# A change to a kernel

A Trainium2 kernel in Tile. Each change is traced through the code before it is run; then its result is given, and at the end why.

## The inputs

From the reference program:

~~~python
kernel_name = 'mk_cond_resid_d2_seqx_r8_4ef627'
~~~

The reference program's inputs, by name, type and shape:

~~~text
x: float32 [64, 32, 512]
itok_B_0_15: int32 [64]
itok_Bx16_0_63: int32 [64, 16]
itok_B_207_1644: int32 [64]
L0_cond_weights: float32 [16, 32, 32]
L1_cond_Wq: float32 [4096, 512]
L1_cond_Wk: float32 [1024, 512]
L1_cond_Wv: float32 [1024, 512]
L1_cond_Wo: float32 [512, 4096]
L1_cond_q_norm_w: float32 [128]
L1_cond_k_norm_w: float32 [128]
L1_cond_k_cache: float32 [64, 32, 8, 128]
L1_cond_v_cache: float32 [64, 32, 8, 128]
~~~

## The kernel

This version passes the check below.

~~~python
import math
from contextlib import ExitStack
import numpy as np
import concourse.bass as bass
import concourse.tile as tile
from concourse import mybir
from concourse.masks import make_identity
from concourse._compat import with_exitstack
F32 = mybir.dt.float32
I32 = mybir.dt.int32
AF = mybir.ActivationFunctionType
ALU = mybir.AluOpType
AX = mybir.AxisListType
PSUM = bass.MemoryType.PSUM
DRAM = bass.MemoryType.DRAM
P = 128
B, S, HID = 64, 32, 512
D, HQ, HK = 128, 32, 8
REP = HQ // HK
PAGES, PSIZE, NPP = 64, 32, 16
L = NPP * PSIZE
LK = L + S
NCOND = 16
BT = P // S
NT = B // BT
NHH = 2
GH = HK // NHH
QH = GH * REP
KC = HID // P
VC = L // P
THETA = 10000.0
EPS = 1e-6
SCALE = 1.0 / math.sqrt(D)
NEG = -1e30
PSLOT = P // PSIZE
TWO_PI = 2.0 * math.pi
C1 = 6.28125
C2 = float((np.float32(TWO_PI - C1).view(np.uint32) & np.uint32(0xFFFFF000)).view(np.float32))
C3 = TWO_PI - C1 - C2
ROUND = 12582912.0
PI_IN = 3.1415925
ZROW = PAGES * PSIZE
DIRECT = 2 * BT
PIECES = PAGES * PSIZE // P
WARM = 24
TRIG = 2
DEN_LOW, DEN_HIGH = 1e-15, 1e15
@with_exitstack
def cond_resid_paged_attention_kernel(
    ctx: ExitStack,
    tc: tile.TileContext,
    x: bass.AP,
    cond: bass.AP,
    lens: bass.AP,
    lens_row: bass.AP,
    pages: bass.AP,
    pages_v: bass.AP,
    w_cond: bass.AP,
    wq: bass.AP,
    wk: bass.AP,
    wv: bass.AP,
    wo: bass.AP,
    qn_w: bass.AP,
    kn_w: bass.AP,
    kt: bass.AP,
    vc: bass.AP,
    inv_freq: bass.AP,
    out: bass.AP,
):
    nc = tc.nc
    HD = D // 2
    const = ctx.enter_context(tc.tile_pool(name="const", bufs=1))
    dram = ctx.enter_context(tc.tile_pool(name="dram", bufs=1, space=DRAM))
    whole = ExitStack()
    whole.enter_context(tc.manual_schedule(engines={mybir.EngineType.SP}))
    opening = ExitStack()
    opening.enter_context(tc.manual_schedule())
    cond_sb = const.tile([P, NT], I32, tag="cond", name="cond_sb")
    nc.sync.dma_start(cond_sb, cond)
    lens_sb = const.tile([P, NT], I32, tag="lens", name="lens_sb")
    nc.scalar.dma_start(lens_sb, lens)
    freq = const.tile([P, HD], F32, tag="freq", name="freq")
    nc.scalar.dma_start(freq, inv_freq.partition_broadcast(P))
    norm_w = {}
    for name, src in (("q", qn_w), ("k", kn_w)):
        norm_w[name] = const.tile([P, D], F32, tag=f"norm_{name}", name=f"norm_{name}")
        nc.scalar.dma_start(norm_w[name], src.partition_broadcast(P))
    pages_sb = const.tile([B, NPP], I32, tag="pages", name="pages_sb")
    nc.scalar.dma_start(pages_sb, pages)
    lens_all_i = const.tile([P, B], I32, tag="lens_all_i", name="lens_all_i")
    nc.scalar.dma_start(lens_all_i, lens_row.partition_broadcast(P))
    part_i = const.tile([P, 1], I32, tag="part_i", name="part_i")
    nc.gpsimd.iota(part_i, pattern=[[0, 1]], base=0, channel_multiplier=1)
    ident = const.tile([P, P], F32, tag="ident", name="ident")
    make_identity(nc, ident)
    row_i = const.tile([P, 1], I32, tag="row_i", name="row_i")
    nc.vector.tensor_scalar(row_i, part_i, S - 1, None, ALU.bitwise_and)
    row = const.tile([P, 1], F32, tag="row", name="row")
    nc.vector.tensor_copy(row, row_i)
    cond_idx = const.tile([P, NT], I32, tag="cond_idx", name="cond_idx")
    nc.vector.tensor_scalar(cond_idx, cond_sb, float(S), row, ALU.mult, ALU.add)
    part = const.tile([P, 1], F32, tag="part", name="part")
    nc.vector.tensor_copy(part, part_i)
    v_idx = const.tile([P, B, VC], I32, tag="v_idx", name="v_idx")
    valid = const.tile([P, DIRECT, VC], F32, tag="valid", name="valid")
    v_row = const.tile([P, DIRECT * VC], I32, tag="v_row", name="v_row")
    pos = const.tile([P, NT], F32, tag="pos", name="pos")
    lens_all = const.tile([P, B], F32, tag="lens_all", name="lens_all")
    cos = const.tile([P, NT, HD], F32, tag="cos", name="cos")
    sin = const.tile([P, NT, HD], F32, tag="sin", name="sin")
    half_pi = const.tile([P, 1], F32, tag="half_pi", name="half_pi")
    minus_half = const.tile([P, GH], F32, tag="minus_half", name="minus_half")
    rden = const.tile([P, NHH * NT * BT, GH], F32, tag="rden", name="rden")
    key_no = {}
    def positions():
        nc.vector.memset(half_pi, math.pi / 2)
        nc.vector.memset(minus_half, -0.5)
        nc.vector.tensor_copy(pos, lens_sb)
        nc.vector.tensor_scalar(pos, pos, row, None, ALU.add)
    def angles(t0, tmp):
        t1 = t0 + TRIG
        n = TRIG * HD
        ang, turns, red = (tmp[:, i, :] for i in range(3))
        nc.vector.tensor_tensor(
            ang.rearrange("p (t f) -> p t f", f=HD),
            freq.unsqueeze(1).to_broadcast([P, TRIG, HD]),
            pos[:, t0:t1].unsqueeze(2).to_broadcast([P, TRIG, HD]),
            ALU.mult,
        )
        nc.vector.tensor_scalar(turns, ang, 1.0 / TWO_PI, ROUND, ALU.mult, ALU.add)
        nc.vector.tensor_scalar(turns, turns, ROUND, None, ALU.subtract)
        nc.vector.scalar_tensor_tensor(red, turns, -C1, ang, ALU.mult, ALU.add)
        nc.vector.scalar_tensor_tensor(red, turns, -C2, red, ALU.mult, ALU.add)
        nc.vector.scalar_tensor_tensor(red, turns, -C3, red, ALU.mult, ALU.add)
        nc.vector.tensor_scalar(red, red, PI_IN, -PI_IN, ALU.min, ALU.max)
        nc.scalar.activation(sin[:, t0:t1, :].rearrange("p t f -> p (t f)"), red, AF.Sin)
        nc.scalar.activation(turns, red, AF.Abs)
        nc.scalar.activation(
            cos[:, t0:t1, :].rearrange("p t f -> p (t f)"),
            turns,
            AF.Sin,
            bias=half_pi,
            scale=-1.0,
        )
    def keys_there(to, n):
        for c in range(VC):
            nc.vector.tensor_scalar(to[:, :, c], lens_all[:, 0:n], key_no[c], None, ALU.is_gt)
    def cached_rows(pages_at):
        row2 = const.tile([P, 1], F32, tag="row2", name="row2")
        nc.vector.tensor_scalar(row2, row, float(NHH), None, ALU.mult)
        nc.vector.tensor_scalar(
            v_row,
            pages_at[:, 0 : DIRECT * VC],
            float(PSIZE * NHH),
            row2,
            ALU.mult,
            ALU.add,
        )
        nc.vector.tensor_copy(lens_all, lens_all_i)
        for c in range(VC):
            key_no[c] = const.tile([P, 1], F32, tag=f"key{c}", name=f"key{c}")
            nc.vector.tensor_scalar_add(key_no[c], part, float(c * P))
        keys_there(valid, DIRECT)
    def table_rows(pages_at, there, at):
        keys_there(there.rearrange("p (b c) -> p b c", c=VC), B)
        past = const.tile([P, 1], F32, tag="past", name="past")
        nc.vector.tensor_scalar_add(past, row, -float(ZROW))
        nc.vector.tensor_scalar(at, pages_at, float(PSIZE), past, ALU.mult, ALU.add)
        nc.vector.tensor_tensor(at, at, there, ALU.mult)
        nc.vector.tensor_scalar_add(
            v_idx.rearrange("p b c -> p (b c)"), at, float(ZROW)
        )
    x1t_d = [
        dram.tile([P, KC * P], F32, tag=f"x1t_d{t}", name=f"x1t_d{t}") for t in range(NT)
    ]
    v_tab = [
        dram.tile([ZROW + 1, GH * (D + 1)], F32, tag=f"v_tab{hh}", name=f"v_tab{hh}")
        for hh in range(NHH)
    ]
    acc_d = [dram.tile([P, HID], F32, tag=f"acc_d{t}", name=f"acc_d{t}") for t in range(NT)]
    def run(exact):
        with ExitStack() as pools:
            steps_of(exact, pools)
    def steps_of(exact, pools):
        def pool(name, bufs, **kw):
            return pools.enter_context(
                tc.tile_pool(name=f"{name}_{int(exact)}", bufs=bufs, **kw)
            )
        wpool = pool("weights", 1)
        kv = pool("kv", 1 if exact else 2)
        act = pool("act", 2)
        work = pool("work", 2)
        small = pool("small", 4)
        if exact:
            ps_s = pool("ps_s", 1, space=PSUM)
            ps_t = pool("ps_t", 2, space=PSUM)
            ps_o = pool("ps_o", 2, space=PSUM)
            ps_p = pool("ps_p", 2, space=PSUM)
        else:
            ps_s = pool("ps_s", 2, space=PSUM)
            ps_o = pool("ps_o", 2, space=PSUM)
            ps_p = pool("ps_p", BT, space=PSUM)
        uid = f"x{int(exact)}"
        v_bufs = [
            wpool.tile([P, VC, GH, D + 1], F32, tag=f"v{i}", name=f"v{i}_{uid}")
            for i in range(2)
        ]
        vn_bufs = [
            wpool.tile([P, GH, D + 1], F32, tag=f"vn{i}", name=f"vn{i}_{uid}")
            for i in range(2)
        ]
        wt = {}
        def load_w(kind, hh, g=0):
            if kind == "q":
                src = wq[:, (hh * QH + g * REP) * D : (hh * QH + (g + 1) * REP) * D]
            elif kind == "o":
                src = wo[(hh * QH + g * REP) * D : (hh * QH + (g + 1) * REP) * D, :]
            else:
                src = (wk if kind == "k" else wv)[:, hh * GH * D : (hh + 1) * GH * D]
            t = wpool.tile(
                [P, 4, 512], F32, tag=f"w{kind}{g}", name=f"w{kind}{g}_{hh}_{uid}"
            )
            wt[kind, hh, g] = t
            if kind == "o" and not exact:
                src = src.rearrange("(h j p) e -> h p j e", h=REP, p=S)
                for h in range(REP):
                    nc.sync.dma_start(t[h * S : (h + 1) * S, :, :], src[h])
                return
            nc.sync.dma_start(t, src.rearrange("(c p) e -> p c e", p=P))
        def load_cond_weights(t):
            w_sel = work.tile([P, S], F32, tag="w_sel", name=f"w_sel_{t}_{uid}")
            nc.gpsimd.indirect_dma_start(
                out=w_sel,
                out_offset=None,
                in_=w_cond,
                in_offset=bass.IndirectOffsetOnAxis(ap=cond_idx[:, t : t + 1], axis=0),
            )
            return w_sel
        def load_x(t):
            xt = work.tile([P, HID], F32, tag="acc", name=f"xt_{t}_{uid}", bufs=3)
            nc.sync.dma_start(xt, x[t * P : (t + 1) * P, :])
            return xt, load_cond_weights(t)
        last_k = []
        def load_k(hh, b):
            k_raw = kv.tile([P, NPP, GH, PSIZE], F32, tag="k_t", name=f"k_t_{hh}_{b}_{uid}")
            with ExitStack() as order:
                if exact and last_k:
                    order.enter_context(tc.issue_after(last_k[0]))
                _, page = nc.values_load_multi_w_load_instructions(
                    pages_sb[b : b + 1, :],
                    engines=[mybir.EngineType.SP],
                    min_val=0,
                    max_val=PAGES - 1,
                    skip_runtime_bounds_check_because="a block table names pages of the cache",
                )
            for j in range(NPP):
                ins = nc.sync.dma_start(
                    k_raw[:, j, :, :].rearrange("p g r -> p (g r)"),
                    kt[hh, bass.ds(page[j], 1)].rearrange("o d e -> (o d) e"),
                )
            last_k[:] = [ins.ins]
            return k_raw
        def mask_v(b, c, raw):
            v_t, ok = v_bufs[b % 2], valid[:, b, c : c + 1]
            nc.vector.tensor_scalar(v_t[:, c, :, 0:D], raw, ok, None, ALU.mult)
            nc.vector.tensor_copy(v_t[:, c, :, D], ok.to_broadcast([P, GH]))
        def load_v(hh, b):
            v_t = v_bufs[b % 2]
            if not exact and not hh and b < DIRECT:
                if b < BT:
                    own = wpool.tile([P, VC, GH, D], F32, tag=f"wo{b}", name=f"raw_{b}")
                for c in range(VC):
                    if b < BT:
                        raw = own[:, c, :, :]
                    else:
                        raw = work.tile([P, GH, D], F32, tag="raw", name=f"raw_{b}_{c}")
                    nc.gpsimd.indirect_dma_start(
                        out=raw.rearrange("p g d -> p (g d)"),
                        out_offset=None,
                        in_=vc,
                        in_offset=bass.IndirectOffsetOnAxis(
                            ap=v_row[:, b * VC + c : b * VC + c + 1], axis=0
                        ),
                    )
                    if b:
                        mask_v(b, c, raw)
                return v_t if b else (v_t, own)
            for c in range(VC):
                nc.gpsimd.indirect_dma_start(
                    out=v_t[:, c, :, :].rearrange("p g d -> p (g d)"),
                    out_offset=None,
                    in_=v_tab[hh],
                    in_offset=bass.IndirectOffsetOnAxis(ap=v_idx[:, b, c : c + 1], axis=0),
                )
            return v_t
        staged = []
        def table_piece(hh, i):
            st = work.tile([P, GH, D + 1], F32, tag="raw", name=f"tab{hh}_{i}")
            nc.vector.memset(st[:, :, D : D + 1], 1.0)
            nc.sync.dma_start(
                st[:, :, 0:D],
                vc.rearrange("(p k h) (g d) -> h k p g d", p=P, h=NHH, g=GH)[hh, i],
            )
            staged.append((hh, i, st))
        def store_piece():
            hh, i, st = staged.pop()
            nc.sync.dma_start(
                v_tab[hh][0:ZROW, :].rearrange("(p k) e -> k p e", p=P)[i],
                st.rearrange("p g d -> p (g d)"),
            )
        def zero_row(hh):
            zeros = work.tile([1, GH * (D + 1)], F32, tag="raw", name=f"zeros{hh}")
            nc.vector.memset(zeros, 0.0)
            nc.sync.dma_start(v_tab[hh][ZROW : ZROW + 1, :], zeros)
        class Step:
            def __init__(self, n):
                self.n, self.hh, self.t = n, n // NT, n % NT
                self.name = f"{n}_{uid}"
                self.qt = {}
        def x1_a(st, mix=True):
            nonlocal x_next
            t = st.t
            if st.hh:
                st.acc = work.tile([P, HID], F32, tag="acc", name=f"acc_{st.name}", bufs=3)
                nc.sync.dma_start(st.acc, acc_d[t])
                st.x1t = work.tile([P, KC, P], F32, tag="x1t", name=f"x1t_{st.name}", bufs=1)
                nc.sync.dma_start(st.x1t.rearrange("p c q -> p (c q)"), x1t_d[t])
                return
            st.acc, w_sel = x_next
            st.bd = bd = work.tile([P, P], F32, tag="bd", name=f"bd_{st.name}")
            nc.gpsimd.memset(bd, 0.0)
            for i in range(BT):
                blk = slice(i * S, (i + 1) * S)
                nc.vector.tensor_copy(bd[blk, blk], w_sel[blk, :])
            if mix:
                x1_c(st)
            if t + 1 < NT and exact:
                x_next = load_x(t + 1)
        def x1_c(st):
            pm = ps_p.tile([P, 512], F32, tag="pp", name=f"pmix_{st.name}")
            nc.tensor.matmul(pm, st.bd, st.acc, start=True, stop=True)
            nc.vector.tensor_tensor(st.acc, pm, st.acc, ALU.add)
        def x1_b(st):
            if st.hh:
                return
            pm = ps_p.tile([P, KC, P], F32, tag="pp", name=f"px1t_{st.name}")
            for c in range(KC):
                nc.tensor.transpose(pm[:, c, :], st.acc[:, c * P : (c + 1) * P], ident)
            st.x1t = work.tile([P, KC, P], F32, tag="x1t", name=f"x1t_{st.name}", bufs=1)
            nc.scalar.copy(st.x1t, pm)
            nc.sync.dma_start(x1t_d[st.t], st.x1t.rearrange("p c q -> p (c q)"))
        def rot_tables(st):
            st.rot = {}
            c, s = cos[:, st.t, :], sin[:, st.t, :]
            for name, w in norm_w.items():
                cw = work.tile(
                    [P, 2, HD],
                    F32,
                    tag=f"cw_{name}",
                    name=f"cw_{name}_{st.name}",
                    bufs=1,
                )
                sw = work.tile(
                    [P, 2, HD],
                    F32,
                    tag=f"sw_{name}",
                    name=f"sw_{name}_{st.name}",
                    bufs=1,
                )
                w1, w2 = w[:, 0:HD], w[:, HD:D]
                nc.gpsimd.tensor_tensor(cw[:, 0, :], w1, c, ALU.mult)
                nc.gpsimd.tensor_tensor(cw[:, 1, :], w2, c, ALU.mult)
                nc.vector.scalar_tensor_tensor(
                    sw[:, 0, :], w2, -1.0, s, ALU.mult, ALU.mult
                )
                nc.gpsimd.tensor_tensor(sw[:, 1, :], w1, s, ALU.mult)
                st.rot[name] = cw, sw
        def project(st, w, name):
            pp = ps_p.tile([P, 512], F32, tag="pp", name=name)
            for c in range(KC):
                nc.tensor.matmul(
                    pp, st.x1t[:, c, :], w[:, c, :], start=(c == 0), stop=(c == KC - 1)
                )
            return pp
        def norm_rope(st, pp, name, kind):
            cw, sw = st.rot[kind]
            p4 = pp.rearrange("p (h e f) -> p h e f", h=4, e=2)
            sq = work.tile([P, 4, D], F32, tag="w2", name=f"sq_{name}", bufs=1)
            nc.scalar.activation(
                sq.rearrange("p h d -> p (h d)"), pp, AF.Square, scale=1.0 / math.sqrt(D)
            )
            ms = small.tile([P, 4], F32, tag="ms", name=f"ms_{name}")
            nc.vector.tensor_reduce(ms, sq, AX.X, ALU.add)
            nc.vector.tensor_scalar_add(ms, ms, EPS)
            rs = small.tile([P, 4], F32, tag="rs", name=f"rs_{name}")
            nc.gpsimd.tensor_tensor(rs, ms, minus_half, ALU.pow)
            r = work.tile([P, 4, 2, HD], F32, tag="w1", name=f"rope_{name}")
            u = work.tile([P, 4, 2, HD], F32, tag="w2", name=f"ropeu_{name}", bufs=1)
            nc.vector.tensor_tensor(
                r.rearrange("p h e f -> p h (e f)"),
                pp.rearrange("p (h d) -> p h d", h=4),
                cw.rearrange("p e f -> p (e f)").unsqueeze(1).to_broadcast([P, 4, D]),
                ALU.mult,
            )
            for e in range(2):
                nc.vector.tensor_tensor(
                    u[:, :, e, :],
                    p4[:, :, 1 - e, :],
                    sw[:, e, :].unsqueeze(1).to_broadcast([P, 4, HD]),
                    ALU.mult,
                )
            nc.vector.tensor_tensor(r, r, u, ALU.add)
            rd = r.rearrange("p h e f -> p h (e f)")
            nc.vector.tensor_tensor(
                rd, rd, rs.unsqueeze(2).to_broadcast([P, 4, D]), ALU.mult
            )
            return rd
        def transposed(rd, name):
            pt = ps_p.tile([P, 4, P], F32, tag="pp", name=f"pt_{name}")
            for h in range(4):
                nc.tensor.transpose(pt[:, h, :], rd[:, h, :], ident)
            return pt
        def k_a(st):
            if st.n or exact:
                rot_tables(st)
            name = f"k_{st.name}"
            pp = project(st, wt["k", st.hh, 0], f"pp_{name}")
            st.k_rope = norm_rope(st, pp, name, "k")
        def k_b(st):
            pt = transposed(st.k_rope, f"k_{st.name}")
            st.kn = act.tile([P, GH, P], F32, tag="kn", name=f"kn_{st.name}")
            nc.scalar.copy(st.kn, pt)
        def v_a(st):
            pp = project(st, wt["v", st.hh, 0], f"pp_v_{st.name}")
            st.vn = vn_bufs[st.n % 2]
            nc.scalar.copy(st.vn[:, :, 0:D], pp.rearrange("p (g d) -> p g d", g=GH))
        def q_a(st, g):
            name = f"q_{st.name}_{g}"
            pp = project(st, wt["q", st.hh, g], f"pp_{name}")
            st.qt[g] = norm_rope(st, pp, name, "q")
        def q_b(st, g):
            pt = transposed(st.qt[g], f"q_{st.name}_{g}")
            qt = act.tile([P, BT, REP, S], F32, tag=f"qt{g}", name=f"qt_{st.name}_{g}")
            nc.scalar.copy(
                qt.rearrange("p b h s -> p h b s"),
                pt.rearrange("p h (b s) -> p h b s", b=BT),
            )
            st.qt[g] = qt
        def out_proj(st):
            po = ps_p.tile([P, HID], F32, tag="pp", name=f"pout_{st.name}")
            for i in range(QH):
                nc.tensor.matmul(
                    po,
                    st.ot[:, i, :],
                    wt["o", st.hh, i // 4][:, i % 4, :],
                    start=(i == 0),
                    stop=(i == QH - 1),
                )
            nc.vector.tensor_tensor(st.acc, po, st.acc, ALU.add)
            if exact or st is steps[-1]:
                store(st)
        def store(st):
            nc.sync.dma_start(
                out[st.t * P : (st.t + 1) * P, :] if st.hh else acc_d[st.t], st.acc
            )
        def new_ot(st):
            st.ot = act.tile([P, QH, P], F32, tag="ot", name=f"ot_{st.name}", bufs=1)
        class Batch:
            def __init__(self, st, bt):
                self.st, self.bt = st, bt
                self.n = st.n * BT + bt
                self.name = f"{st.name}_{bt}"
                self.b = st.t * BT + bt
                self.k_raw = load_k(st.hh, self.b)
                self.k, self.pr = {}, {}
            def load_values(self):
                self.v_t = load_v(self.st.hh, self.b)
        last = {}
        def queries(ba, g):
            return ba.st.qt[g][:, ba.bt].rearrange("p h s -> p (h s)")
        def head_keys(ba, g):
            k = work.tile([P, NPP, PSIZE], F32, tag="kh", name=f"kh_{ba.name}_{g}", bufs=4)
            last["dve"] = nc.vector.tensor_copy(k, ba.k_raw[:, :, g, :]).ins
            ba.k[g] = k.rearrange("p j r -> p (j r)")
        def scores(ba, g):
            ps = ps_s.tile([P, VC, P], F32, tag="ps", name=f"ps_{ba.name}_{g}")
            for c in range(VC):
                nc.tensor.matmul(
                    ps[:, c, :],
                    ba.k[g][:, c * P : (c + 1) * P],
                    queries(ba, g),
                    start=True,
                    stop=True,
                )
            pr = work.tile([P, VC, P], F32, tag="pr", name=f"pr_{ba.name}_{g}", bufs=3)
            last["act"] = nc.scalar.activation(pr, ps, AF.Exp, scale=SCALE).ins
            ba.pr[g] = pr
        def new_scores(st):
            ps = ps_p.tile([P, GH, P], F32, tag="pp", name=f"psn_{st.name}")
            for g in range(GH):
                for bt in range(BT):
                    own = slice(bt * S, (bt + 1) * S)
                    nc.tensor.matmul(
                        ps[own, g, :],
                        st.kn[:, g, own],
                        st.qt[g][:, bt].rearrange("p h s -> p (h s)"),
                        start=True,
                        stop=True,
                    )
            st.pn = work.tile([P, GH, P], F32, tag="pn", name=f"pn_{st.name}", bufs=1)
            nc.scalar.activation(st.pn, ps, AF.Exp, scale=SCALE)
        def new_values(st, g0):
            if g0 == 0:
                st.nv = work.tile(
                    [P, BT, GH, D + 1], F32, tag="nv", name=f"nv_{st.name}", bufs=1
                )
            pv = [
                ps_p.tile([P, 2, D + 1], F32, tag="pp", name=f"pnv_{st.name}_{g0}_{bt}")
                for bt in range(BT)
            ]
            for i in range(2):
                for bt in range(BT):
                    own = slice(bt * S, (bt + 1) * S)
                    nc.tensor.matmul(
                        pv[bt][:, i, :],
                        st.pn[own, g0 + i, :],
                        st.vn[own, g0 + i, :],
                        start=True,
                        stop=True,
                    )
            for bt in range(BT):
                nc.scalar.copy(st.nv[:, bt, g0 : g0 + 2, :], pv[bt])
        def values(ba, g):
            if g % 2 == 0:
                ba.po = ps_o.tile([P, 2, D + 1], F32, tag="po", name=f"po_{ba.name}_{g}")
            for c in range(VC):
                nc.tensor.matmul(
                    ba.po[:, g % 2, :],
                    ba.pr[g][:, c, :],
                    ba.v_t[:, c, g, :],
                    start=(c == 0),
                    stop=(c == VC - 1),
                )
            if g == 0:
                ba.o = work.tile([P, GH, D], F32, tag="o", name=f"o_{ba.name}", bufs=1)
            if g % 2:
                both = slice(g - 1, g + 1)
                t = ba.st.nv[:, ba.bt, both, :]
                nc.vector.tensor_tensor(t, ba.po, t, ALU.add)
                rd = rden[:, ba.n, both]
                nc.vector.reciprocal(rd, t[:, :, D])
                nc.vector.tensor_tensor(
                    ba.o[:, both, :],
                    t[:, :, 0:D],
                    rd.unsqueeze(2).to_broadcast([P, 2, D]),
                    ALU.mult,
                )
        def turn(ba):
            nc.vector.transpose(
                ba.st.ot[:, :, ba.bt * S : (ba.bt + 1) * S],
                ba.o.rearrange("p g (j d) -> p (g j) d", d=S),
            )
        def exact_batch(ba, key_no):
            st, bt = ba.st, ba.bt
            ba.load_values()
            vn_b = kv.tile([S, GH, D + 1], F32, tag="vn_b", name=f"vn_b_{ba.name}")
            nc.gpsimd.dma_start(vn_b, st.vn[bt * S : (bt + 1) * S, :, :])
            mask = kv.tile([P, LK], F32, tag="mask", name=f"mask_{ba.name}")
            nc.vector.tensor_scalar(
                mask, key_no, lens_all[:, ba.b : ba.b + 1], NEG, ALU.is_ge, ALU.mult
            )
            for g in range(GH):
                name = f"{ba.name}_{g}"
                q = queries(ba, g)
                ps = ps_s.tile([P, LK], F32, tag="ps", name=f"ps_{name}")
                nc.tensor.matmul(
                    ps[:, 0:L], q, ba.k_raw[:, :, g, :], start=True, stop=True
                )
                nc.tensor.matmul(
                    ps[:, L:LK],
                    q,
                    st.kn[:, g, bt * S : (bt + 1) * S],
                    start=True,
                    stop=True,
                )
                p = work.tile([P, LK], F32, tag="sm", name=f"sm_{name}")
                nm = small.tile([P, 1], F32, tag="nm", name=f"nm_{name}")
                nc.vector.tensor_tensor_reduce(
                    p, ps, mask, -SCALE, 3.0e38, ALU.add, ALU.min, nm
                )
                den = small.tile([P, 1], F32, tag="den", name=f"den_{name}")
                nc.scalar.activation(p, p, AF.Exp, bias=nm, scale=-1.0, accum_out=den)
                rd = small.tile([P, 1], F32, tag="rd", name=f"rd_{name}")
                nc.vector.reciprocal(rd, den)
                nc.vector.tensor_scalar(p, p, rd, None, ALU.mult)
                pt = ps_t.tile([P, VC, P], F32, tag="pt", name=f"ppt_{name}")
                for c in range(VC):
                    nc.tensor.transpose(pt[:, c, :], p[:, c * P : (c + 1) * P], ident)
                po = ps_o.tile([P, 2, P], F32, tag="po", name=f"po_{name}")
                nc.tensor.transpose(po[0:S, 1, :], p[:, L:LK], ident)
                pts = work.tile([P, VC + 1, P], F32, tag="pts", name=f"pts_{name}")
                nc.scalar.copy(pts[:, 0:VC, :], pt)
                nc.scalar.copy(pts[0:S, VC, :], po[0:S, 1, :])
                o = po[:, 0, :]
                for c in range(VC):
                    nc.tensor.matmul(
                        o, ba.v_t[:, c, g, 0:D], pts[:, c, :], start=(c == 0), stop=False
                    )
                nc.tensor.matmul(
                    o, vn_b[:, g, 0:D], pts[0:S, VC, :], start=False, stop=True
                )
                nc.vector.tensor_copy(
                    st.ot[:, g * REP : (g + 1) * REP, bt * S : (bt + 1) * S],
                    o.rearrange("p (h s) -> p h s", h=REP),
                )
        steps = [Step(n) for n in range(NHH * NT)]
        x_next = load_x(0)
        if exact:
            nc.gpsimd.memset(vn_bufs[0], 0.0)
            nc.gpsimd.memset(vn_bufs[1], 0.0)
            key_no = wpool.tile([P, LK], F32, tag="key_no", name="key_no")
            key_no_i = work.tile([P, LK], I32, tag="sm", name="key_no_i")
            nc.gpsimd.iota(key_no_i, pattern=[[1, LK]], base=0, channel_multiplier=0)
            nc.vector.tensor_copy(key_no, key_no_i)
            nc.vector.memset(key_no[:, L:LK], -1e9)
            for st in steps:
                if st.t == 0:
                    load_w("k", st.hh)
                    load_w("v", st.hh)
                    for g in range(GH):
                        load_w("q", st.hh, g)
                        load_w("o", st.hh, g)
                x1_a(st)
                x1_b(st)
                k_a(st)
                k_b(st)
                v_a(st)
                for g in range(GH):
                    q_a(st, g)
                    q_b(st, g)
                new_ot(st)
                for bt in range(BT):
                    exact_batch(Batch(st, bt), key_no)
                out_proj(st)
            return
        first, second = steps[0:2]
        load_w("q", 0, 0)
        load_w("k", 0)
        load_w("v", 0)
        load_w("q", 0, 1)
        batch = Batch(first, 0)
        load_w("q", 0, 2)
        x_second = load_x(1)
        load_w("q", 0, 3)
        later = Batch(first, 1)
        warm = ps_p.tile([P, P], F32, tag="pp", name="warm")
        for _ in range(WARM):
            nc.tensor.matmul(warm, ident, ident, start=True, stop=True)
        pages_at = work.tile([P, B * VC], I32, tag="pr", name="pages_at", bufs=3)
        nc.scalar.dma_start(pages_at, pages_v)
        positions()
        trig = work.tile([P, 3, TRIG * HD], F32, tag="trig", name="trig0", bufs=1)
        angles(0, trig)
        x1_a(first, mix=False)
        x1_c(first)
        x1_b(first)
        rot_tables(first)
        cached_rows(pages_at)
        nc.vector.memset(vn_bufs[0][:, :, D : D + 1], 1.0)
        nc.vector.memset(vn_bufs[1][:, :, D : D + 1], 1.0)
        trig = work.tile([P, 3, TRIG * HD], F32, tag="trig", name="trig1", bufs=1)
        angles(TRIG, trig)
        rows_at = work.tile([P, 2, B * VC], F32, tag="pr", name="rows_at", bufs=3)
        table_rows(pages_at, rows_at[:, 0, :], rows_at[:, 1, :])
        q_a(first, 0)
        k_a(first)
        batch.v_t, raw = load_v(0, 0)
        head_keys(batch, 0)
        head_keys(batch, 1)
        v_a(first)
        head_keys(batch, 2)
        head_keys(batch, 3)
        q_a(first, 1)
        q_b(first, 0)
        k_b(first)
        x_next = x_second
        x1_a(second, mix=False)
        for c in range(VC):
            mask_v(0, c, raw[:, c, :, :])
        q_a(first, 2)
        scores(batch, 0)
        q_a(first, 3)
        q_b(first, 1)
        scores(batch, 1)
        values(batch, 0)
        x1_c(second)
        q_b(first, 2)
        scores(batch, 2)
        x1_b(second)
        head_keys(later, 0)
        head_keys(later, 1)
        v_a(second)
        q_b(first, 3)
        scores(batch, 3)
        new_scores(first)
        later.load_values()
        new_values(first, 0)
        values(batch, 1)
        new_values(first, 2)
        head_keys(later, 2)
        head_keys(later, 3)
        values(batch, 2)
        opening.close()
        def pieces(st):
            do = {
                0: (x1_a,),
                2: (x1_b,),
                4: (k_a, (q_a, 0)),
                5: ((q_a, 1),),
                6: (v_a, k_b, (q_b, 0)),
                8: ((q_a, 2), (q_b, 1)),
                10: ((q_a, 3), (q_b, 2)),
                13: ((q_b, 3),),
            }
            if st is second:
                do[6] = (k_b, (q_b, 0))
            return do
        valued, turned = (batch, GH - 1), batch
        new_ot(first)
        batch, later = later, Batch(first, 2)
        x_next = load_x(2)
        i_table = 0
        for st in steps:
            if st.n:
                new_ot(st)
            ahead = steps[st.n + 1] if st.n + 1 < len(steps) else None
            fill = pieces(ahead) if ahead else {}
            for bt in range(0 if st.n else 1, BT):
                this = batch
                for g in range(GH):
                    slot = bt * GH + g
                    scores(this, g)
                    if slot == 0:
                        new_scores(st)
                    if slot in (1, 2):
                        new_values(st, 2 * (slot - 1))
                    for piece in fill.get(slot, ()):
                        if isinstance(piece, tuple):
                            piece[0](ahead, piece[1])
                        else:
                            piece(ahead)
                    if slot == 3:
                        out_proj(steps[st.n - 1])
                        if st.n + 1 < NT // TRIG:
                            tmp = work.tile(
                                [P, 3, TRIG * HD], F32, tag="trig", name=f"trig_{st.n}", bufs=1
                            )
                            with tc.issue_after(last["dve"]), tc.issue_after(last["act"]):
                                angles((st.n + 1) * TRIG, tmp)
                    if slot == 5 and st.n:
                        store(steps[st.n - 1])
                    if slot == 6 and 0 < st.n and st.n + 2 < NT:
                        x_next = load_x(st.n + 2)
                    for i in range(len(staged)):
                        store_piece()
                    if st.n < 2 and i_table < PIECES and g != 2:
                        table_piece(0, i_table)
                        i_table += 1
                    if 4 <= st.n < 12 and slot in (5, 9):
                        table_piece(1, 2 * (st.n - 4) + slot // 8)
                    if st.n in (1, 12) and slot == 11:
                        zero_row(st.n // 12)
                    if st.n in (0, NT) and slot in (12, 13, 14, 15):
                        load_w("o", st.hh, slot - 12)
                    if st.t == NT - 2 and st.hh + 1 < NHH:
                        if slot == 11:
                            load_w("k", st.hh + 1)
                            load_w("v", st.hh + 1)
                        if slot in (12, 13):
                            for i in range(2):
                                load_w("q", st.hh + 1, 2 * (slot - 12) + i)
                    if valued is not None:
                        values(*valued)
                    valued = this, g
                    if g == 1 and turned is not None:
                        turn(turned)
                    if later is not None:
                        head_keys(later, g)
                        if g == 2:
                            later.load_values()
                turned = this
                batch, later = later, None
                n = st.n * BT + bt + 2
                if n < NHH * NT * BT:
                    later = Batch(steps[n // BT], n % BT)
        values(*valued)
        turn(turned)
        out_proj(steps[-1])
        rd = rden.rearrange("p n g -> p (n g)")
        good = work.tile([P, NHH * NT * BT * GH], F32, tag="w1", name="good")
        nc.vector.tensor_scalar(good, rd, DEN_LOW, None, ALU.is_ge)
        nc.vector.scalar_tensor_tensor(good, rd, DEN_HIGH, good, ALU.is_le, ALU.mult)
        count = small.tile([P, 1], F32, tag="ms", name="count")
        nc.vector.tensor_reduce(count, good, AX.X, ALU.add)
        ones = small.tile([P, 1], F32, tag="rs", name="ones")
        nc.vector.memset(ones, 1.0)
        pc = ps_p.tile([1, 1], F32, tag="pp", name="pcount")
        nc.tensor.matmul(pc, count, ones, start=True, stop=True)
        nc.vector.tensor_scalar(
            redo, pc, float(P * NHH * NT * BT * GH), None, ALU.not_equal
        )
    redo = const.tile([1, 1], I32, tag="redo", name="redo")
    run(False)
    whole.close()
    again = nc.values_load(redo[0:1, 0:1])
    with tc.If(again > 0):
        run(True)
def _laid_out(i):
    c = np.ascontiguousarray
    by_token = lambda a: c(np.repeat(a, S).reshape(NT, P).T)
    bt = i["itok_Bx16_0_63"]
    return {
        "x": c(i["x"]).reshape(B * S, HID),
        "cond": by_token(i["itok_B_0_15"]),
        "lens": by_token(i["itok_B_207_1644"]),
        "lens_row": c(i["itok_B_207_1644"]).reshape(1, B),
        "pages": c(bt),
        "pages_v": c(np.repeat(bt.reshape(B * VC, PSLOT), PSIZE, axis=1).T),
        "w_cond": c(i["L0_cond_weights"]).reshape(NCOND * S, S),
        "wq": c(i["L1_cond_Wq"].T),
        "wk": c(i["L1_cond_Wk"].T),
        "wv": c(i["L1_cond_Wv"].T),
        "wo": c(i["L1_cond_Wo"].T),
        "qn_w": c(i["L1_cond_q_norm_w"]).reshape(1, D),
        "kn_w": c(i["L1_cond_k_norm_w"]).reshape(1, D),
        "kt": c(
            i["L1_cond_k_cache"]
            .reshape(PAGES, PSIZE, NHH, GH, D)
            .transpose(2, 0, 4, 3, 1)
        ).reshape(NHH, PAGES, D, GH * PSIZE),
        "vc": c(i["L1_cond_v_cache"]).reshape(PAGES * PSIZE * NHH, GH * D),
        "inv_freq": (THETA ** (-np.arange(0, D, 2) / D)).astype(np.float32).reshape(1, D // 2),
    }
def kernel(**inputs):
    import concourse.bacc as _bacc
    from concourse.bass_utils import run_bass_kernel_spmd as _run
    nc = _bacc.Bacc("TRN2", target_bir_lowering=False, num_devices=1)
    arrays, args = {}, []
    for name, a in _laid_out({k: np.asarray(v) for k, v in inputs.items()}).items():
        arrays[f"in_{name}_dram"] = a
        args.append(
            nc.dram_tensor(
                f"in_{name}_dram", a.shape, mybir.dt.from_np(a.dtype), kind="ExternalInput"
            ).ap()
        )
    args.append(nc.dram_tensor("out_0_dram", (B * S, HID), F32, kind="ExternalOutput").ap())
    with tile.TileContext(nc) as tc:
        cond_resid_paged_attention_kernel(tc, *args)
    r = _run(nc, [arrays], core_ids=[0])
    return r.results[0]["out_0_dram"].reshape(B, S, HID)
~~~

## The check

Each version is built for the chip and then run in the instruction-level simulator with its race detector on. The run must end, and the outputs must be finite and agree with the reference within bounds. A version can fail by a data race, a semaphore race, a deadlock, NaN or inf, wrong values, a read of memory that it has not written, or a refusal by the build. The simulator fills memory that was never written with NaN and refuses most reads of bytes that still belong to an earlier tile. Tile gives a tile its slot at its first write; tiles of one tag take their slots in the order in which the code first writes them, while other ready work may be reordered; a deadlock over slots is found when the kernel is built.

## Change 1, to the kernel above

~~~diff
--- before.py
+++ after.py
@@ -40,8 +40,8 @@
 ROUND = 12582912.0
 PI_IN = 3.1415925
 ZROW = PAGES * PSIZE
-DIRECT = 2 * BT
-PIECES = PAGES * PSIZE // P
+DIRECT = BT + 2
+PARTS = 4
 WARM = 24
 TRIG = 2
 DEN_LOW, DEN_HIGH = 1e-15, 1e15
@@ -110,6 +110,7 @@
     sin = const.tile([P, NT, HD], F32, tag="sin", name="sin")
     half_pi = const.tile([P, 1], F32, tag="half_pi", name="half_pi")
     minus_half = const.tile([P, GH], F32, tag="minus_half", name="minus_half")
+    table_one = const.tile([P, ZROW // P * GH], F32, tag="table_one", name="table_one")
     rden = const.tile([P, NHH * NT * BT, GH], F32, tag="rden", name="rden")
     key_no = {}
     def positions():
@@ -209,6 +210,7 @@
             wpool.tile([P, GH, D + 1], F32, tag=f"vn{i}", name=f"vn{i}_{uid}")
             for i in range(2)
         ]
+        last = {}
         wt = {}
         def load_w(kind, hh, g=0):
             if kind == "q":
@@ -260,9 +262,12 @@
                 )
             last_k[:] = [ins.ins]
             return k_raw
-        def mask_v(b, c, raw):
+        def mask_v(b, c, raw, eng=None):
             v_t, ok = v_bufs[b % 2], valid[:, b, c : c + 1]
-            nc.vector.tensor_scalar(v_t[:, c, :, 0:D], raw, ok, None, ALU.mult)
+            if eng is nc.scalar:
+                nc.scalar.activation(v_t[:, c, :, 0:D], raw, AF.Copy, scale=ok)
+            else:
+                nc.vector.tensor_scalar(v_t[:, c, :, 0:D], raw, ok, None, ALU.mult)
             nc.vector.tensor_copy(v_t[:, c, :, D], ok.to_broadcast([P, GH]))
         def load_v(hh, b):
             v_t = v_bufs[b % 2]
@@ -282,9 +287,9 @@
                             ap=v_row[:, b * VC + c : b * VC + c + 1], axis=0
                         ),
                     )
-                    if b:
+                    if b >= BT:
                         mask_v(b, c, raw)
-                return v_t if b else (v_t, own)
+                return v_t if b >= BT else (v_t, own)
             for c in range(VC):
                 nc.gpsimd.indirect_dma_start(
                     out=v_t[:, c, :, :].rearrange("p g d -> p (g d)"),
@@ -293,20 +298,18 @@
                     in_offset=bass.IndirectOffsetOnAxis(ap=v_idx[:, b, c : c + 1], axis=0),
                 )
             return v_t
-        staged = []
-        def table_piece(hh, i):
-            st = work.tile([P, GH, D + 1], F32, tag="raw", name=f"tab{hh}_{i}")
-            nc.vector.memset(st[:, :, D : D + 1], 1.0)
+        def table_ones(hh):
             nc.sync.dma_start(
-                st[:, :, 0:D],
-                vc.rearrange("(p k h) (g d) -> h k p g d", p=P, h=NHH, g=GH)[hh, i],
-            )
-            staged.append((hh, i, st))
-        def store_piece():
-            hh, i, st = staged.pop()
+                v_tab[hh][0:ZROW, :].rearrange("(p k) (g e) -> p k g e", p=P, g=GH)[
+                    :, :, :, D : D + 1
+                ],
+                table_one.rearrange("p (k g e) -> p k g e", g=GH, e=1),
+            )
+        def table_part(hh, i):
+            rows = slice(i * ZROW // PARTS, (i + 1) * ZROW // PARTS)
             nc.sync.dma_start(
-                v_tab[hh][0:ZROW, :].rearrange("(p k) e -> k p e", p=P)[i],
-                st.rearrange("p g d -> p (g d)"),
+                v_tab[hh][rows, :].rearrange("n (g e) -> n g e", g=GH)[:, :, 0:D],
+                vc.rearrange("(n h) (g d) -> h n g d", h=NHH, g=GH)[hh, rows],
             )
         def zero_row(hh):
             zeros = work.tile([1, GH * (D + 1)], F32, tag="raw", name=f"zeros{hh}")
@@ -393,7 +396,7 @@
             nc.vector.tensor_reduce(ms, sq, AX.X, ALU.add)
             nc.vector.tensor_scalar_add(ms, ms, EPS)
             rs = small.tile([P, 4], F32, tag="rs", name=f"rs_{name}")
-            nc.gpsimd.tensor_tensor(rs, ms, minus_half, ALU.pow)
+            last["pool"] = nc.gpsimd.tensor_tensor(rs, ms, minus_half, ALU.pow).ins
             r = work.tile([P, 4, 2, HD], F32, tag="w1", name=f"rope_{name}")
             u = work.tile([P, 4, 2, HD], F32, tag="w2", name=f"ropeu_{name}", bufs=1)
             nc.vector.tensor_tensor(
@@ -421,7 +424,7 @@
                 nc.tensor.transpose(pt[:, h, :], rd[:, h, :], ident)
             return pt
         def k_a(st):
-            if st.n or exact:
+            if st.n > 1 or exact:
                 rot_tables(st)
             name = f"k_{st.name}"
             pp = project(st, wt["k", st.hh, 0], f"pp_{name}")
@@ -475,12 +478,18 @@
                 self.k, self.pr = {}, {}
             def load_values(self):
                 self.v_t = load_v(self.st.hh, self.b)
-        last = {}
+                if isinstance(self.v_t, tuple):
+                    self.v_t, raw = self.v_t
+                    for c in range(VC):
+                        mask_v(self.b, c, raw[:, c, :, :])
         def queries(ba, g):
             return ba.st.qt[g][:, ba.bt].rearrange("p h s -> p (h s)")
-        def head_keys(ba, g):
+        def head_keys(ba, g, eng=None):
             k = work.tile([P, NPP, PSIZE], F32, tag="kh", name=f"kh_{ba.name}_{g}", bufs=4)
-            last["dve"] = nc.vector.tensor_copy(k, ba.k_raw[:, :, g, :]).ins
+            if eng is nc.scalar:
+                nc.scalar.copy(k, ba.k_raw[:, :, g, :])
+            else:
+                last["dve"] = nc.vector.tensor_copy(k, ba.k_raw[:, :, g, :]).ins
             ba.k[g] = k.rearrange("p j r -> p (j r)")
         def scores(ba, g):
             ps = ps_s.tile([P, VC, P], F32, tag="ps", name=f"ps_{ba.name}_{g}")
@@ -646,16 +655,20 @@
         first, second = steps[0:2]
         load_w("q", 0, 0)
         load_w("k", 0)
-        load_w("v", 0)
         load_w("q", 0, 1)
         batch = Batch(first, 0)
         load_w("q", 0, 2)
+        load_w("v", 0)
+        load_w("q", 0, 3)
         x_second = load_x(1)
-        load_w("q", 0, 3)
         later = Batch(first, 1)
-        warm = ps_p.tile([P, P], F32, tag="pp", name="warm")
-        for _ in range(WARM):
-            nc.tensor.matmul(warm, ident, ident, start=True, stop=True)
+        table_ones(0)
+        def keep_warm(n):
+            warm = ps_p.tile([P, P], F32, tag="pp", name="warm")
+            for _ in range(n):
+                nc.tensor.matmul(warm, ident, ident, start=True, stop=True)
+        nc.gpsimd.memset(table_one, 1.0)
+        keep_warm(WARM)
         pages_at = work.tile([P, B * VC], I32, tag="pr", name="pages_at", bufs=3)
         nc.scalar.dma_start(pages_at, pages_v)
         positions()
@@ -663,47 +676,48 @@
         angles(0, trig)
         x1_a(first, mix=False)
         x1_c(first)
+        keep_warm(6)
         x1_b(first)
+        keep_warm(4)
         rot_tables(first)
         cached_rows(pages_at)
         nc.vector.memset(vn_bufs[0][:, :, D : D + 1], 1.0)
         nc.vector.memset(vn_bufs[1][:, :, D : D + 1], 1.0)
         trig = work.tile([P, 3, TRIG * HD], F32, tag="trig", name="trig1", bufs=1)
         angles(TRIG, trig)
-        rows_at = work.tile([P, 2, B * VC], F32, tag="pr", name="rows_at", bufs=3)
-        table_rows(pages_at, rows_at[:, 0, :], rows_at[:, 1, :])
+        batch.v_t, raw = load_v(0, 0)
         q_a(first, 0)
         k_a(first)
-        batch.v_t, raw = load_v(0, 0)
-        head_keys(batch, 0)
-        head_keys(batch, 1)
-        v_a(first)
-        head_keys(batch, 2)
-        head_keys(batch, 3)
+        for g in range(GH):
+            head_keys(batch, g, nc.scalar)
         q_a(first, 1)
         q_b(first, 0)
+        scores(batch, 0)
+        for c in range(VC):
+            mask_v(0, c, raw[:, c, :, :], nc.scalar)
+        q_a(first, 2)
         k_b(first)
         x_next = x_second
         x1_a(second, mix=False)
-        for c in range(VC):
-            mask_v(0, c, raw[:, c, :, :])
-        q_a(first, 2)
-        scores(batch, 0)
-        q_a(first, 3)
+        v_a(first)
         q_b(first, 1)
         scores(batch, 1)
         values(batch, 0)
-        x1_c(second)
+        q_a(first, 3)
+        rot_tables(second)
         q_b(first, 2)
         scores(batch, 2)
+        head_keys(later, 0, nc.scalar)
+        head_keys(later, 1, nc.scalar)
+        x1_c(second)
         x1_b(second)
-        head_keys(later, 0)
-        head_keys(later, 1)
+        rows_at = work.tile([P, 2, B * VC], F32, tag="w1", name="rows_at")
+        table_rows(pages_at, rows_at[:, 0, :], rows_at[:, 1, :])
+        later.load_values()
         v_a(second)
         q_b(first, 3)
         scores(batch, 3)
         new_scores(first)
-        later.load_values()
         new_values(first, 0)
         values(batch, 1)
         new_values(first, 2)
@@ -714,7 +728,7 @@
         def pieces(st):
             do = {
                 0: (x1_a,),
-                2: (x1_b,),
+                3: (x1_b,),
                 4: (k_a, (q_a, 0)),
                 5: ((q_a, 1),),
                 6: (v_a, k_b, (q_b, 0)),
@@ -729,7 +743,6 @@
         new_ot(first)
         batch, later = later, Batch(first, 2)
         x_next = load_x(2)
-        i_table = 0
         for st in steps:
             if st.n:
                 new_ot(st)
@@ -761,15 +774,14 @@
                         store(steps[st.n - 1])
                     if slot == 6 and 0 < st.n and st.n + 2 < NT:
                         x_next = load_x(st.n + 2)
-                    for i in range(len(staged)):
-                        store_piece()
-                    if st.n < 2 and i_table < PIECES and g != 2:
-                        table_piece(0, i_table)
-                        i_table += 1
-                    if 4 <= st.n < 12 and slot in (5, 9):
-                        table_piece(1, 2 * (st.n - 4) + slot // 8)
-                    if st.n in (1, 12) and slot == 11:
-                        zero_row(st.n // 12)
+                    if st.n == 0 and slot in (4, 5, 6, 7):
+                        table_part(0, slot - 4)
+                    if st.n == 5 and slot == 5:
+                        table_ones(1)
+                    if 6 <= st.n < 10 and slot == 5:
+                        table_part(1, st.n - 6)
+                    if st.n in (0, 10) and slot == 8:
+                        zero_row(st.n // 10)
                     if st.n in (0, NT) and slot in (12, 13, 14, 15):
                         load_w("o", st.hh, slot - 12)
                     if st.t == NT - 2 and st.hh + 1 < NHH:
@@ -787,7 +799,8 @@
                     if later is not None:
                         head_keys(later, g)
                         if g == 2:
-                            later.load_values()
+                            with tc.issue_after(last["pool"]):
+                                later.load_values()
                 turned = this
                 batch, later = later, None
                 n = st.n * BT + bt + 2
~~~

### Trace

1. The diff, hunk by hunk.
- Constants: `DIRECT` 8 to 6; `PIECES` goes, `PARTS = 4` comes. `valid` becomes [128,6,4] and `v_row` [128,24].
- New const tile `table_one`, [128, 2048//128*4] = [128,64] F32, 256 bytes per partition.
- `last = {}` moves to the top of `steps_of`.
- `mask_v` and `head_keys` gain a ScalarE form.
- `load_v` returns a tuple for every b < 4 on its direct path; `load_values` unpacks it and masks.
- `table_piece`/`store_piece` become `table_ones` (SBUF to DRAM, column D) and `table_part` (DRAM to DRAM, columns 0:D).
- `norm_rope` records `last["pool"]`; `k_a` builds tables only for n > 1 or in the exact pass.
- Opening: weight loads reordered, `table_ones(0)`, `keep_warm`, memset of `table_one`, `rows_at` moved to tag `w1`, projections and scores reordered.
- Steady loop: `x1_b` moves to slot 3; table schedule replaced; `later.load_values()` under `issue_after`.

2. Indices after `DIRECT = 6`. `load_v` takes the direct path for b 0..5. The last `v_row` column read is 5*4+3 = 23 of 24, and the last `valid` row is 5 of 6. `pages_at[:, 0 : DIRECT * VC]` is 24 columns, matching `v_row`. `PIECES` has no remaining reader in the changed loop. This closes.

3. Tuple return. Are b = 1, 2, 3 masked before use? `load_values` does `self.v_t, raw = self.v_t` and then masks four c. Batch 0 calls `load_v(0, 0)` directly and masks with `mask_v(0, c, raw[:, c, :, :], nc.scalar)` before `values(batch, 0)`. Batches 4 and 5 mask inside `load_v` because `b >= BT`. Column D is written by the `tensor_copy` in `mask_v` in every form. This closes.

4. Tags `wo1`..`wo3` are shared with `load_w("o", ...)`. `own` is 4*4*128 = 2048 floats, as is [4,512]. Batch 2 loads at step 0 slot 6 (bt 1, g 2) and batch 3 at slot 10. The "o" weights come at slots 12..15, later in code, so first-write order within each tag agrees with need. This closes.

5. Table coverage. `table_part(0, i)` moves rows i*512 to (i+1)*512, so four trips cover 0..2047. The source view `(n h) (g d) -> h n g d` at hh gives row 2n+hh, which at hh = 0 matches `v_row` as page*64 + 2*row. Destination columns 0:D and D are disjoint, so `table_ones` and `table_part` do not fight over bytes. `zero_row(0)` writes row 2048 at slot 8. The first table reader is b = 6, loaded as `later` at step 1, slot 6, after all of these. For hh = 1, ones come at step 5, parts at 6..9 and the zero row at 10; its first reader is loaded near the end of step 15. Coverage closes if the content of `table_one` is good.

6. Who writes `table_one`? `table_ones(hh)` reads it as the DMA source: `table_one.rearrange("p (k g e) -> p k g e", g=GH, e=1)`. The allocation only names the tile. The opening reads, in order: `later = Batch(first, 1)`, `table_ones(0)`, the `def keep_warm`, then `nc.gpsimd.memset(table_one, 1.0)`. The call is executed where it stands, so the DMA is traced before the memset. `def keep_warm` has no effect on that order.
- Is there an earlier writer? The setup section only makes the tile. `positions()` fills `half_pi` and `minus_half`, not `table_one`. The search ends with the single memset.
- Could the dependency tracking invert the pair? A read traced first and a write traced second form a write-after-read edge: the memset waits for the DMA, never the reverse. The `opening` block is also under `tc.manual_schedule()`.
- So the SP-queue DMA reads 64 floats in each of 128 partitions that nothing has written. A tile also gets its slot at its first write, which lies after this read.

7. Consequence if the read were let through: column D of `v_tab[0]` would hold the NaN fill, and later denominators for b >= 6 would be NaN. The read itself, however, comes first, in the opening, long before any output. `table_ones(1)` at step 5 follows the memset and is sound.

8. `pages_at` and tag `pr`, three slots. First writes are `pages_at`, `pr` of scores 0, 1, then 2, while `table_rows` still reads `pages_at` after `scores(batch, 2)`. Does the fourth tile need the slot of `pages_at`? `values(batch, 0)` precedes `scores(batch, 2)` and is the last reader of `pr` 0, so that slot is free to take. Even a wait on `pages_at` itself would involve VectorE work: `x1_c(second)`'s add and `table_rows`, whose operands need no ScalarE result queued behind that exp. No cycle is seen.

9. `rows_at` under tag `w1`: 2*256 floats equals the 512 of `rope`, with two slots. The preceding tiles are the ropes of q 2 and q 3. `q_b(first, 2)` has transposed the first of them before `rows_at` is written, so a slot frees. `table_rows` precedes the first use of `v_idx`. This closes.

10. Rotation tables. `cw_*`/`sw_*` have one buffer each. `rot_tables(second)` comes after `q_a(first, 3)`, the last reader of the first tables; `k_a` of step 1 skips its own by `st.n > 1`. `cos` for t = 1 is filled by `angles(0, trig)`, which covers t = 0 and 1. This closes.

11. New operands. ScalarE `activation(..., AF.Copy, scale=ok)` takes a [128,1] scale from `valid`; the Trainium skill's ScalarE page allows per-partition pointer operands for scale. `nc.scalar.copy` of keys is SBUF to SBUF. `keep_warm` writes 128 fp32 columns, within one bank, with `start=True`. `last["pool"]` is set by `norm_rope` before the loop needs it. The destination of `table_ones` is many 4-byte runs: 64 per partition, 8192 in all, well below the 65,535 per engine that the skill's DMA page states. These close.

12. Weighing. The one fault is in step 6, and it holds on every schedule: `table_ones(0)` reads `table_one` before its only writer. The likeliest report is a read of unwritten memory; a build stop on a tile that has no slot is a smaller possibility, and NaN would appear only later. The forecast is failure by an unwritten read.

Verdict before the run: it reads memory that it has not written, or goes out of bounds (chance of passing: 4 in 100).

### Result

The version read memory that it had not written, or went out of bounds.

~~~text
RuntimeError: Attempt to read data for sbuf tensor table_one_102 (id: 28) accessed memory that's uninitialized
~~~

## Trying a fix

Step 6 found this fault: the message's `table_one_102` is the tile `table_one`, read as the source by `table_ones(0)` ahead of its only writer, `nc.gpsimd.memset(table_one, 1.0)`. The id 28 and the suffix 102 only label the tensor. The memset has to stand before that call.

~~~diff
--- before.py
+++ after.py
@@ -663,4 +663,5 @@
         x_second = load_x(1)
         later = Batch(first, 1)
+        nc.gpsimd.memset(table_one, 1.0)
         table_ones(0)
         def keep_warm(n):
@@ -668,5 +669,4 @@
             for _ in range(n):
                 nc.tensor.matmul(warm, ident, ident, start=True, stop=True)
-        nc.gpsimd.memset(table_one, 1.0)
         keep_warm(WARM)
         pages_at = work.tile([P, B * VC], I32, tag="pr", name="pages_at", bufs=3)
~~~

The memset fills all 64 columns of 128 partitions, and the DMA after it gets a read-after-write wait; `table_ones(1)` follows much later. The new wait of SP on Pool should close no cycle: Pool's earlier work needs only `cond_idx`, whose load SP issued at the start. The kernel was built before, so slots closed then. What remains is a race or wrong value that the early stop hid, which weighs moderately. Chance of passing: 83 in 100.

The patched version passed the check.

The run confirms the cause and the cure: the memset now feeds `table_ones(0)`, and change 1 stays whole. It tested both hunks together, not on a chip. The forecast's "`cond_idx`, whose load SP issued" is inexact: SP loads `cond_sb`, from which VectorE computes `cond_idx`. SP's queue now waits at that DMA for Pool's memset; moving the call below the old memset would order the pair too, but that was not run.

## Why change 1 failed

The deciding rule is the check's refusal of a read of memory that the version has not written; the code's order of calls brings it into play. Before the change, `table_piece` ran `nc.vector.memset(st[:, :, D : D + 1], 1.0)` on each piece before `store_piece` copied it out.

A chip would be harmed too: column D would take whatever SBUF held. The `DEN_LOW`/`DEN_HIGH` test catches only extreme, negative or NaN denominators. Leftover zeros would leave a plausible denominator from the new keys alone, and wrong output.

The trace in hindsight. The forecast was right, and by the real cause. Step 6 decided it, by ending the search for a writer at one memset that follows the read. Recounted: 16*4 = 64 floats per partition, 6*4 = 24 columns of `v_row`, 4*512 = 2048 table rows, 2*256 = 512 floats for `rows_at`. The first table reader, batch 6, does load at step 1 slot 6. The result settles step 12's doubt: the build went through and the simulator made the refusal. The patched version keeps the slot orders of steps 8 and 9, so those closures hold at the build, where a deadlock over slots is found, and in the simulator. The slot choice is not printed, but step 8 argued both cases, the slot of `pr` 0 and that of `pages_at`.

To carry over. When a change adds or moves a read of a tile, by a DMA or by an engine, find the lines that write the bytes read and check that they execute before the call that issues the read. A function definition in between writes nothing until it is called.
